# A change to a kernel

A Trainium2 kernel in raw Bass. Each change is traced through the code before it is run; then its result is given, and at the end why.

## The inputs

The reference program's inputs, by name, type and shape:

~~~text
x: float32 [16, 128, 256]
ctx_2048: float32 [16, 128, 256]
g_xattn: float32 [1]
g_ffn: float32 [1]
L0_xattn_theta_w: float32 [64, 128]
L0_xattn_theta_b: float32 [64]
L0_xattn_phi_w: float32 [64, 128]
L0_xattn_phi_b: float32 [64]
L0_xattn_g_w: float32 [64, 128]
L0_xattn_g_b: float32 [64]
L0_xattn_ln_gamma: float32 [64, 256]
L0_xattn_ln_beta: float32 [64, 256]
L0_xattn_out_w: float32 [128, 64]
L0_xattn_out_b: float32 [128]
L0_ffn_w_gate: float32 [1024, 256]
L0_ffn_w_up: float32 [1024, 256]
L0_ffn_w_down: float32 [256, 1024]
~~~

## The kernel

This version passes the check below. Parts that the changes do not touch are left out, as marked.

~~~python
import concourse.bass as bass
from concourse import mybir
from contextlib import ExitStack
def gated_cross_attention_mx_ffn(nc, x, ctx_in, g_xattn, g_ffn, theta_w, theta_b, phi_w, phi_b, g_w, g_b,
                                 ln_gamma, ln_beta, out_w, out_b, w_gate, w_up, w_down, y):
    F32, BF16, I32, FP8 = mybir.dt.float32, mybir.dt.bfloat16, mybir.dt.int32, mybir.dt.float8e4
    ALU, ACT, AX = mybir.AluOpType, mybir.ActivationFunctionType, mybir.AxisListType
    B, D, T = x.shape
    L = theta_w.shape[0]
    I = w_gate.shape[0]
    P = 128
    assert D == P and 2 * L == P and B % 2 == 0 and T == 2 * P
    PAIRS = B // 2
    HT = T // P
    EPS = 1e-5
    MXB = 32
    NB = T // MXB
# ... lines 18 to 20 left out
    EXPONENT = 0x7F800000
    TINY = 2.0 ** -120
    stack = ExitStack()
    with stack:
# ... lines 25 to 28 left out
        nat_tp = sb("nat_tp", [P, D])
        nat_g = sb("nat_g", [L, D])
        nat_ow = sb("nat_ow", [P, 2, L])
        bias_theta = sb("bias_theta", [P, 1])
        bias_phi = sb("bias_phi", [P, 1])
        bias_g = sb("bias_g", [P, L])
        bias_out = sb("bias_out", [P, 1])
        gamma = sb("gamma", [P, T])
        beta = sb("beta", [P, T])
        gates = sb("gates", [P, 2])
        tanh_g = sb("tanh_g", [P, 2])
# ... lines 40 to 48 left out
        xin = [sb(f"xin{s}", [P, 2, T]) for s in range(2)]
        cin = [sb(f"cin{s}", [P, 2, T]) for s in range(2)]
        st1 = sb("st1", [P, 2, 6])
        mv1 = [sb(f"mv1_{s}", [P, 2, 2]) for s in range(2)]
# ... lines 53 to 58 left out
        gx = [sb(f"gx{s}", [P, 2, HT, L]) for s in range(2)]
# ... lines 60 to 62 left out
        prob = [sb(f"prob{s}", [P, 2, HT, T]) for s in range(2)]
        probT = sb("probT", [P, 2, HT, T])
        st2 = sb("st2", [P, 6])
        mv2 = sb("mv2", [P, 2])
        lat_stat = sb("lat_stat", [P, 2])
        mom = [sb(f"mom{s}", [P, 2]) for s in range(2)]
        negvar = sb("negvar", [P, 1])
        ve2 = sb("ve2", [P, 1])
        rstd2 = sb("rstd2", [P, 1])
        lna = sb("lna", [P, T])
        lnb = sb("lnb", [P, T])
        hlat = sb("hlat", [P, T])
        gctx = sb("gctx", [P, 2, T])
        x2 = sb("x2", [P, B, T])
        st3 = sb("st3", [P, 2, 6])
        mv3_pair = sb("mv3_pair", [P, 2, 2])
# ... lines 79 to 83 left out
        wraw = [sb(f"wraw{s}", [P, 3, T]) for s in range(2)]
        wamax = sb("wamax", [P, 3 * NB])
        wpow = sb("wpow", [P, 3 * NB])
        wscale = sb("wscale", [P, 3 * NB])
        wscale16 = [sb(f"wscale16_{s}", [P, 3 * NB], BF16) for s in range(2)]
        wrecip = [sb(f"wrecip{s}", [P, 3 * NB]) for s in range(2)]
        wy = [sb(f"wy{s}", [P, 3 * T]) for s in range(2)]
        wmagic = [sb(f"wmagic{s}", [P, 3 * T]) for s in range(2)]
        wt = sb("wt", [P, 3 * T])
        wq = [sb(f"wq{s}", [P, 3 * T]) for s in range(2)]
        wclip = sb("wclip", [P, 3, MXB, NB], BF16)
        wqb = sb("wqb", [P, 3, MXB, NB], BF16)
# ... lines 96 to 98 left out
        raw = [sb(f"raw{s}", [P, NG * T]) for s in range(2)]
        amax = sb("amax", [P, NG * NB])
        apow = sb("apow", [P, NG * NB])
        ascale = sb("ascale", [P, NG * NB])
        ascale16 = sb("ascale16", [P, NG * NB], BF16)
        arecip = sb("arecip", [P, NG * NB])
        q8 = sb("q8", [P, NG * T], FP8)
        qclip = sb("qclip", [P, NG * T], BF16)
        quant = sb("quant", [P, NG, HT, P], BF16)
        xqT = [sb(f"xqT{s}", [P, 2, HT, P], BF16) for s in range(2)]
        silu = [sb(f"silu{s}", [P, I]) for s in range(2)]
        iqT = [sb(f"iqT{s}", [P, CH, P], BF16) for s in range(2)]
# ... lines 111 to 130 stand in the diff
        c_in = [sem(f"c_in{s}") for s in range(2)]
        w_in = [sem(f"w_in{s}") for s in range(2)]
        y_out = [sem(f"y_out{s}") for s in range(2)]
# ... lines 134 to 137 left out
        ln1_bn, ln1_mv, ln1_ve, ln1_rstd, xn1_ok = sem("ln1_bn"), sem("ln1_mv"), sem("ln1_ve"), sem("ln1_rstd"), sem("xn1_ok")
        ln1_nmean, ln1_shift = sem("ln1_nmean"), sem("ln1_shift")
        theta_mm, phi_mm, g_mm, thph_ok, g_ok = sem("theta_mm"), sem("phi_mm"), sem("g_mm"), sem("thph_ok"), sem("g_ok")
        score_mm, max_ok, exp_ok, rinv_ok, norm_ok = sem("score_mm"), sem("max_ok"), sem("exp_ok"), sem("rinv_ok"), sem("norm_ok")
        probT_mm, probT_ok, pv_mm = sem("probT_mm"), sem("probT_ok"), sem("pv_mm")
        tx_bn, tx_mv, tx_stat, mom_mm, mom_ok, negvar_ok = (
            sem("tx_bn"), sem("tx_mv"), sem("tx_stat"), sem("mom_mm"), sem("mom_ok"), sem("negvar_ok"))
        tx_ve, tx_rstd, lna_ok, lnb_ok, hlat_ok, out_mm = (
            sem("tx_ve"), sem("tx_rstd"), sem("lna_ok"), sem("lnb_ok"), sem("hlat_ok"), sem("out_mm"))
        gctx_ok, x2pre_ok, x2_ok, ln3_bn, ln3_mv = sem("gctx_ok"), sem("x2pre_ok"), sem("x2_ok"), sem("ln3_bn"), sem("ln3_mv")
        w_amax, w_pow, w_scale, w_recip, w_y, w_exp, w_magic = (
            sem("w_amax"), sem("w_pow"), sem("w_scale"), sem("w_recip"), sem("w_y"), sem("w_exp"), sem("w_magic"))
        w_t, w_q, w_clip, w_qb, wT_mm, wT_ok = sem("w_t"), sem("w_q"), sem("w_clip"), sem("w_qb"), sem("wT_mm"), sem("wT_ok")
        ln3_aggr = sem("ln3_aggr")
# ... lines 152 to 159 left out
        class Pair:
            def __init__(self, j, s):
                self.j, self.s, self.k = j, s, 2 * j + s
            def shift(self, n):
                q = self.s + n
                return Pair(self.j + q // 2, q % 2)
            def exists(self):
                return not isinstance(self.k, int) or 0 <= self.k < PAIRS
            def later_than(self, n):
                return not isinstance(self.k, int) or self.k > n
            def up_to(self, n):
                return min(self.k + n + 1, PAIRS) if isinstance(self.k, int) else self.k + n + 1
            def at(self, n, size):
                return slice(n, n + size) if isinstance(n, int) else bass.ds(n, size)
            def one(self):
                return self.at(self.k, 1)
            def half(self):
                return self.at(self.j, 1)
            def batches(self):
                return self.at(2 * self.k, 2)
            def batch(self, b):
                return self.at(2 * self.k + b, 1)
# ... lines 182 to 192 left out
        def both_phases(eng, step_a, step_b):
            each_step(eng, step_a, first=0, last=PAIRS - 1, **LOOP)
            for n in range(2):
                step_a(Pair(PAIRS // 2, n))
                step_b(Pair(0, 0).shift(n - 1))
            each_step(eng, step_b, first=1, last=PAIRS + 1, **LOOP)
        EARLY = PAIRS - 2
        block = stack.enter_context(nc.Block())
        @block.sync
        def _(sp):
            def load_x(q):
                if q.later_than(1):
                    sp.wait_ge(xn1_ok, q.k - 1)
                    sp.wait_ge(x2pre_ok, q.k - 1)
                sp.dma_start(xin[q.s][:], x[q.batches()].rearrange("b d t -> d b t")).then_inc(x_in[q.s], 16)
            def load_ctx(q):
                if q.later_than(1):
                    sp.wait_ge(theta_mm, q.k - 1)
                sp.dma_start(cin[q.s][:], ctx_in[q.batches()].rearrange("b d t -> d b t")).then_inc(c_in[q.s], 16)
            def load_weights(q):
                if q.later_than(1):
                    sp.wait_ge(w_y, q.k - 1)
                for n, w in enumerate((w_gate, w_up)):
                    sp.dma_start(wraw[q.s][:, n, :],
                                 w.rearrange("(c p) h -> p c h", p=P)[:, q.one(), :]).then_inc(w_in[q.s], 16)
                sp.dma_start(wraw[q.s][:, 2, :],
                             w_down[q.s * P:(q.s + 1) * P, :].rearrange("p (c f) -> p c f", f=T)[:, q.half(), :])\
# ... lines 220 to 224 left out
            load_x(Pair(0, 0))
            sp.dma_start(nat_tp[0:L, :], theta_w).then_inc(proj_in, 16)
            sp.dma_start(nat_g[:], g_w).then_inc(proj_in, 16)
            load_ctx(Pair(0, 0))
            load_weights(Pair(0, 0))
            load(Pair(0, 1))
            each_step(sp, load, first=2, last=PAIRS - 1, first_loop=2, loops=(PAIRS - 2) // 2)
            def store(q):
                sp.wait_ge(y_ok, q.k + 1)
                sp.dma_start(y[q.batches()].rearrange("b d t -> d b t"), yout[q.s][:]).then_inc(y_out[q.s], 16)
            each_step(sp, store, first=0, last=PAIRS - 1, first_loop=0, loops=PAIRS // 2)
            for s in range(2):
                sp.wait_ge(y_out[s], 16 * (PAIRS // 2))
        @block.gpsimd
        def _(pool):
# ... lines 240 to 244 left out
                g.affine_select(out=m[:], in_=m[:], compare_op=ALU.not_equal, fill=1.0, base=0,
                                pattern=[[-1, P]], channel_multiplier=1).then_inc(ident_ok, 1)
            g.memset(neg_half[:], -0.5).then_inc(const_ok, 1)
# ... lines 248 to 253 stand in the diff
                g.tensor_tensor(ve1[q.s][:], mv1[q.s][:, :, 1], eps[:, 0:2], ALU.add).then_inc(ln1_ve, 1)
                pool.wait_ge(ln1_ve, q.k + 1)
                g.tensor_tensor(rstd1[q.s][:], ve1[q.s][:], neg_half[:, 0:2], ALU.pow).then_inc(ln1_rstd, 1)
                pool.wait_ge(ln1_nmean, q.k + 1)
                pool.wait_ge(ln1_rstd, q.k + 1)
                g.tensor_tensor(shift1[q.s][:], nmean1[:], rstd1[q.s][:], ALU.mult).then_inc(ln1_shift, 1)
            def rstd_latent(q):
                pool.wait_ge(negvar_ok, q.k + 1)
                g.tensor_tensor(ve2[:], eps[:, 0:1], negvar[:], ALU.subtract).then_inc(tx_ve, 1)
                pool.wait_ge(tx_ve, q.k + 1)
                g.tensor_tensor(rstd2[:], ve2[:], neg_half[:, 0:1], ALU.pow).then_inc(tx_rstd, 1)
            def gated_residual(q):
                g.tensor_scalar(gctx[:], cin[q.s][:], bias_out[:], tanh_g[:, 0:1], ALU.add, ALU.mult).then_inc(gctx_ok, 1)
                pool.wait_ge(gctx_ok, q.k + 1)
                g.tensor_tensor(x2[:, q.batches(), :], gctx[:], xin[q.s][:], ALU.add).then_inc(x2pre_ok, 1)
            def scale_weights(q):
                pool.wait_ge(w_recip, q.k + 1)
                if q.later_than(1):
                    pool.wait_ge(w_magic, q.k - 1)
                g.tensor_tensor(wy[q.s][:].rearrange("p (n w) -> p n w", w=MXB),
                                wraw[q.s][:].rearrange("p m (n w) -> p (m n) w", w=MXB),
                                wrecip[q.s][:].unsqueeze(2).broadcast_to([P, 3 * NB, MXB]), ALU.mult).then_inc(w_y, 1)
            def round_weights(q):
                pool.wait_ge(w_magic, q.k + 1)
                g.tensor_tensor(wt[:], wy[q.s][:], wmagic[q.s][:], ALU.add).then_inc(w_t, 1)
                pool.wait_ge(w_t, q.k + 1)
                if q.later_than(1):
                    pool.wait_ge(w_clip, q.k - 1)
                g.tensor_tensor(wq[q.s][:], wt[:], wmagic[q.s][:], ALU.subtract).then_inc(w_q, 1)
            def step(q):
                if q.exists():
                    pool.wait_ge(c_in[q.s], 16 * (q.j + 1))
# ... lines 286 to 297 stand in the diff
                    rstd_x2(1, slice(0, EARLY))
            def rstd_x2(n, pairs):
                pool.wait_ge(ln3_mv, pairs.stop)
                at = slice(2 * pairs.start, 2 * pairs.stop)
                g.tensor_tensor(nmean3[:, at], mv3[:, at, 0], neg_one[:, at], ALU.mult).then_inc(ln3_nmean, 1)
                g.tensor_tensor(ve3[:, at], mv3[:, at, 1], eps[:, at], ALU.add).then_inc(ln3_ve, 1)
                pool.wait_ge(ln3_ve, n)
                g.tensor_tensor(rstd3[:, at], ve3[:, at], neg_half[:, at], ALU.pow).then_inc(ln3_rstd, 1)
                pool.wait_ge(ln3_nmean, n)
# ... lines 307 to 313 stand in the diff
            rstd_x2(2, slice(EARLY, PAIRS))
# ... lines 315 to 333 stand in the diff
                act.wait_ge(probT_mm, q.k + 1)
                if q.later_than(0):
                    act.wait_ge(pv_mm, q.k)
                s.activation(probT[:], ps_pT, ACT.Copy).then_inc(probT_ok, 1)
            def theta_phi_out(q):
                act.wait_ge(phi_mm, q.k + 1)
                if q.later_than(0):
                    act.wait_ge(score_mm, q.k)
                s.activation(thph[:, 0, :], ps_thph[:, 0, :], ACT.Identity, bias=bias_theta[:])
                s.activation(thph[:, 1, :], ps_thph[:, 1, :], ACT.Identity, bias=bias_phi[:]).then_inc(thph_ok, 1)
            def latent_relu(q):
                act.wait_ge(lnb_ok, q.k + 1)
                if q.later_than(0):
                    act.wait_ge(out_mm, q.k)
                s.activation(hlat[:], lnb[:], ACT.Relu).then_inc(hlat_ok, 1)
            def weights_out(q):
                act.wait_ge(wT_mm, q.k + 1)
                s.activation(wT[:, :, q.one(), :].rearrange("p (b r) c n -> p b r (c n)", b=2),
                             ps_wT_all.rearrange("p b (r n) -> p b r n", n=P), ACT.Copy).then_inc(wT_ok, 1)
            def exps(q):
                act.wait_ge(max_ok, q.k + 1)
                if q.later_than(1):
# ... lines 356 to 361 left out
                last.then_inc(exp_ok, 1)
            def apply_x(q):
                act.wait_ge(ln1_shift, q.k + 1)
                if q.later_than(1):
                    act.wait_ge(g_mm, q.k - 1)
                for b in range(2):
                    last = s.activation(xn1[q.s][:, b, :], xin[q.s][:, b, :], ACT.Identity,
                                        bias=shift1[q.s][:, b:b + 1], scale=rstd1[q.s][:, b:b + 1])
                last.then_inc(xn1_ok, 1)
            def normalise(q):
                act.wait_ge(rinv_ok, q.k + 1)
                for b in range(2):
                    for t in range(HT):
                        c = b * HT + t
                        last = s.activation(prob[q.s][:, b, t, :], prob[q.s][:, b, t, :], ACT.Copy,
# ... lines 377 to 394 stand in the diff
                act.wait_ge(gate_mm, 2 * q.k + t + 1)
                if q.later_than(0):
                    act.wait_ge(inter_ok, 2 * q.k + t - 1)
                s.activation(silu[t][:], ps_gate, ACT.Silu).then_inc(silu_ok, 1)
            def inner_out(q, t):
                act.wait_ge(iqT_mm, 2 * q.k + t + 1)
                if q.later_than(0):
                    act.wait_ge(down_mm, q.k)
                s.activation(iqT[t][:], ps_iT[t], ACT.Copy).then_inc(iqT_ok, 1)
            def tokens_out(q):
                act.wait_ge(xqT_mm, q.k + 1)
                if q.later_than(1):
                    act.wait_ge(up_mm, 2 * q.k - 2)
                s.activation(xqT[q.s][:].rearrange("p t h n -> p (t h) n"), ps_xT, ACT.Copy).then_inc(xqT_ok, 1)
            def apply_x2(q):
                act.wait_ge(ln3_shift, 1 if isinstance(q.k, int) and q.k < EARLY else 2)
                if q.later_than(1):
                    act.wait_ge(q_q8, q.k - 1)
                for b in range(2):
                    last = s.activation(raw[q.s][:, b * T:(b + 1) * T], x2[:, q.batch(b), :].rearrange("p b t -> p (b t)"),
                                        ACT.Identity, bias=shift3[:, q.batch(b)], scale=rstd3[:, q.batch(b)])
# ... lines 416 to 427 left out
            apply_x(Pair(0, 0))
            act.wait_ge(gate_in, 32)
            s.activation(tanh_g[:], gates[:], ACT.Tanh).then_inc(tanh_ok, 1)
            act.wait_ge(bias_in, 64)
            both_phases(act, step_a, step_b)
        @block.vector
        def _(dve):
            v = nc.vector
            v.memset(avg[:], 0.0).then_inc(zeroed_avg, 1)
# ... lines 437 to 457 stand in the diff
                    dve.wait_ge(pv_mm, q.k - 1)
                v.tensor_tensor(gx[q.s][:].rearrange("p b h l -> p (b h) l"), ps_g.rearrange("p (n l) -> p n l", l=L),
                                bias_g[:].unsqueeze(1).broadcast_to([P, 2 * HT, L]), ALU.add).then_inc(g_ok, 1)
            def row_max(q):
                dve.wait_ge(score_mm, q.k + 1)
                v.tensor_reduce(nmax[q.s][:], ps_sc.rearrange("p b a s -> p (b a) s"), AX.X, ALU.max,
                                negate=True).then_inc(max_ok, 1)
            def inverse_power(out, power):
                return v.tensor_scalar(out.bitcast(I32), power.bitcast(I32), -1.0, float(254 << 23), ALU.mult, ALU.add)
            def row_sum_inverse(q):
                dve.wait_ge(exp_ok, q.k + 1)
# ... lines 469 to 522 stand in the diff
                        dve.wait_ge(w_y, w.k - 1)
# ... lines 524 to 575 stand in the diff
                at = XG * T + t * I
                v.tensor_tensor(raw[q.s][:, at:at + I], silu[t][:], ps_up, ALU.mult).then_inc(inter_ok, 1)
            def final(q):
                dve.wait_ge(down_mm, q.k + 1)
                if q.later_than(1):
                    dve.wait_ge(y_out[q.s], 16 * q.j)
                v.scalar_tensor_tensor(yout[q.s][:], ps_dn, tanh_g[:, 1:2], x2[:, q.batches(), :], ALU.mult, ALU.add)\
                 .then_inc(y_ok, 1)
            def quantise(n, x_q, mm_q, i_q, f_q):
                g0 = 0 if x_q.exists() else XG
                g1 = NG if i_q.exists() else XG
                if g1 > g0:
                    g_, nb = g1 - g0, (g1 - g0) * NB
                    blk, el = slice(g0 * NB, g1 * NB), slice(g0 * T, g1 * T)
                    src = raw[n.s][:, el].rearrange("p (n w) -> p n w", w=MXB)
                    if x_q.exists():
                        dve.wait_ge(xn3_ok, x_q.k + 1)
                    if i_q.exists():
                        dve.wait_ge(inter_ok, 2 * i_q.k + 2)
                    v.tensor_reduce(amax[:, blk], src, AX.X, ALU.max, apply_absolute_value=True).then_inc(q_amax, 1)
                    dve.wait_ge(q_amax, n.k + 1)
                    v.tensor_scalar(apow[:, blk].bitcast(I32), amax[:, blk].bitcast(I32), EXPONENT, None,
                                    ALU.bitwise_and).then_inc(q_pow, 1)
                    dve.wait_ge(q_pow, n.k + 1)
                    v.tensor_scalar(ascale[:, blk], apow[:, blk], TINY, 16.0, ALU.max, ALU.mult).then_inc(q_scale, 1)
                    dve.wait_ge(q_scale, n.k + 1)
                    inverse_power(arecip[:, blk], ascale[:, blk]).then_inc(q_recip, 1)
                    dve.wait_ge(q_recip, n.k + 1)
                    v.tensor_scalar(ascale16[:, blk], apow[:, blk], TINY, 16.0, ALU.max, ALU.mult)
                    v.tensor_tensor(q8[:, el].rearrange("p (n w) -> p n w", w=MXB), src,
                                    arecip[:, blk].unsqueeze(2).broadcast_to([P, nb, MXB]), ALU.mult,
# ... lines 607 to 610 left out
                if g1 > g0:
                    v.tensor_scalar(qclip[:, el].rearrange("p (g w n) -> p g n w", g=g_, w=MXB),
                                    q8[:, el].rearrange("p (g n w) -> p g n w", g=g_, w=MXB), 7.5 / 64, -7.5 / 64,
# ... lines 614 to 618 left out
                if g1 > g0:
                    dve.wait_ge(q_clip, n.k + 1)
                    if i_q.later_than(0) and i_q.exists():
                        dve.wait_ge(iqT_mm, 2 * i_q.k)
                    if x_q.later_than(0) and x_q.exists():
                        dve.wait_ge(xqT_mm, x_q.k)
                    v.tensor_tensor(quant[:, g0:g1].rearrange("p g h n -> p g (h n)").rearrange("p g (w n) -> p g w n", w=MXB),
                                    qclip[:, el].rearrange("p (g w n) -> p g w n", g=g_, w=MXB),
                                    ascale16[:, blk].rearrange("p (g n) -> p g n", g=g_).unsqueeze(2)
                                    .broadcast_to([P, g_, MXB, NB]), ALU.mult).then_inc(q_ok, 1)
# ... lines 629 to 636 stand in the diff
            both_phases(dve, step_a, step_b)
        @block.tensor
# ... lines 639 to 645 stand in the diff
            pe.wait_ge(projT_ok, 1)
            pe.wait_ge(avg_ok, 1)
            half = [slice(0, L), slice(L, P)]
            def theta(q):
                pe.wait_ge(c_in[q.s], 16 * (q.j + 1))
                if q.later_than(0):
                    pe.wait_ge(thph_ok, q.k)
                for b in range(2):
                    last = t_.matmul(ps_thph[half[b], 0, :], thetaT, cin[q.s][:, b, :], start=True, stop=True)
                last.then_inc(theta_mm, 1)
            def phi_g(q):
                pe.wait_ge(xn1_ok, q.k + 1)
                for b in range(2):
                    last = t_.matmul(ps_thph[half[b], 1, :], phiT, xn1[q.s][:, b, :], start=True, stop=True)
                last.then_inc(phi_mm, 1)
                if q.later_than(0):
                    pe.wait_ge(g_ok, q.k)
                for b in range(2):
                    for h in range(HT):
                        n = b * HT + h
                        last = t_.matmul(ps_g[:, n * L:(n + 1) * L], xn1[q.s][:, b, h * P:(h + 1) * P], gT,
                                         start=True, stop=True)
                last.then_inc(g_mm, 1)
            def scores(q):
                pe.wait_ge(thph_ok, q.k + 1)
                if q.later_than(0):
                    pe.wait_ge(exp_ok, q.k)
                for t in range(HT):
                    for b in range(2):
                        last = t_.matmul(ps_sc[:, b, t, :], thph[half[b], 0, t * P:(t + 1) * P], thph[half[b], 1, :],
                                         start=True, stop=True)
# ... lines 677 to 686 stand in the diff
                            last = t_.transpose(ps_pT[:, b, h, t * P:(t + 1) * P], prob[q.s][:, b, t, h * P:(h + 1) * P],
                                                ident[:])
                last.then_inc(probT_mm, 1)
# ... lines 690 to 696 stand in the diff
                        last = t_.matmul(ps_tx[half[b], :], gx[q.s][:, b, h, :], probT[:, b, h, :],
                                         start=(h == 0), stop=(h == HT - 1))
                last.then_inc(pv_mm, 1)
            def moments(q):
                pe.wait_ge(tx_stat, q.k + 1)
# ... lines 702 to 715 stand in the diff
                        last = t_.transpose(ps_wT16[2 * m + h], src, ident16[:])
                last.then_inc(wT_mm, 1)
# ... lines 718 to 742 stand in the diff
                last.then_inc(xqT_mm, 1)
            def project(q, t, row, dst, done):
                for n in range(2):
                    for h in range(HT):
                        last = t_.matmul(dst[:, n * 512:(n + 1) * 512], xqT[q.s][:, t, h, :],
                                         wT[:, row + h, n * 4:(n + 1) * 4, :], start=(h == 0), stop=(h == HT - 1))
                last.then_inc(done, 1)
            def gate(q, t):
                pe.wait_ge(xqT_ok, q.k + 1)
                if t or q.later_than(0):
# ... lines 753 to 772 stand in the diff
            def down(q):
# ... lines 774 to 780 stand in the diff
                        g, h = c // 2, c % 2
                        last = t_.matmul(ps_dn[:, t, :], iqT[t][:, c, :], wT[:, 4 + h, 2 * g:2 * g + 2, :],
                                         start=(c == 0), stop=(c == CH - 1))
                last.then_inc(down_mm, 1)
            def step_b(q):
                if q.exists():
                    tokens_transpose(q)
                    gate(q, 0)
# ... lines 789 to 792 left out
                if q.exists():
                    gate(q, 1)
# ... lines 795 to 799 left out
_INS = ["x", "ctx_2048", "g_xattn", "g_ffn", "L0_xattn_theta_w", "L0_xattn_theta_b", "L0_xattn_phi_w", "L0_xattn_phi_b",
# ... lines 801 to 817 left out
~~~

## The check

Each version is built for the chip and then run in the instruction-level simulator with its race detector on. The run must end, and the outputs must be finite and agree with the reference within bounds. A version can fail by a data race, a semaphore race, a deadlock, NaN or inf, wrong values, a read of memory that it has not written, or a refusal by the build. The simulator fills memory that was never written with NaN and refuses most reads of bytes that still belong to an earlier tile.

## Change 1, to the kernel above

~~~diff
--- before.py
+++ after.py
@@ -111,20 +111,20 @@
         yout = [sb(f"yout{s}", [P, 2, T]) for s in range(2)]
         ps = stack.enter_context(nc.psum_tensor("ps", [P, 8, 512], F32))
         ps_thph = ps[:, 0, :].rearrange("p (a t) -> p a t", a=2)
-        ps_g = ps[:, 7, 0:T]
+        ps_g = ps[:, 1, 0:T]
         ps_tx = ps[:, 6, 0:T]
         ps_sc = ps[:, 2:4, :].rearrange("p b (a s) -> p b a s", a=HT)
         ps_pT = ps[:, 4:6, :].rearrange("p b (a t) -> p b a t", a=HT)
-        ps_out = ps[:, 4:6, 0:T]
-        ps_mom = ps[:, 6, T:T + 2]
+        ps_mom = ps[:, 7, 0:2]
+        ps_out = ps[:, 6:8, T:2 * T]
         ps_wT16 = [ps[:, 4 + m // 3, 320:512].bitcast(BF16)[:, (m % 3) * P:(m % 3 + 1) * P] for m in range(6)]
         ps_wT_all = ps[:, 4:6, 320:512].bitcast(BF16)
         ps_projT = ps[:, 4, 0:5 * L]
-        ps_gate = ps[:, 0:2, :].rearrange("p b n -> p (b n)")
-        ps_up = ps[:, 2:4, :].rearrange("p b n -> p (b n)")
+        ps_gate = ps[:, 2:4, :].rearrange("p b n -> p (b n)")
+        ps_up = ps[:, 6:8, :].rearrange("p b n -> p (b n)")
         ps_iT = [ps[:, 4 + t, :].bitcast(BF16).rearrange("p (c n) -> p c n", n=P) for t in range(2)]
-        ps_xT = ps[:, 7, 0:T].bitcast(BF16).rearrange("p (c n) -> p c n", n=P)
-        ps_dn = ps[:, 6, :].rearrange("p (t h) -> p t h", t=2)
+        ps_xT = ps[:, 0, 0:T].bitcast(BF16).rearrange("p (c n) -> p c n", n=P)
+        ps_dn = ps[:, 1, :].rearrange("p (t h) -> p t h", t=2)
         proj_in, param_in, gate_in = sem("proj_in"), sem("param_in"), sem("gate_in")
         bias_in, bias_g_in = sem("bias_in"), sem("bias_g_in")
         x_in = [sem(f"x_in{s}") for s in range(2)]
@@ -248,6 +248,12 @@
             g.memset(eps[:], EPS).then_inc(const_ok, 1)
             g.memset(neg_one[:], -1.0).then_inc(const_ok, 1)
             pool.wait_ge(const_ok, 3)
+            for n, gate in enumerate((g_xattn, g_ffn)):
+                pool.dma_start(gates[:, n:n + 1], gate.partition_broadcast(P)).then_inc(gate_in, 16)
+            halves = [slice(0, L), slice(L, P)]
+            for half in halves:
+                pool.dma_start(bias_theta[half, :], theta_b.unsqueeze(1)).then_inc(bias_in, 16)
+                pool.dma_start(bias_phi[half, :], phi_b.unsqueeze(1)).then_inc(bias_in, 16)
             def rstd_x(q):
                 pool.wait_ge(ln1_mv, q.k + 1)
                 g.tensor_tensor(nmean1[:], mv1[q.s][:, :, 0], neg_one[:, 0:2], ALU.mult).then_inc(ln1_nmean, 1)
@@ -286,12 +292,11 @@
                     pool.wait_ge(x_in[q.s], 16 * (q.j + 1))
                 if q.shift(-2).exists():
                     rstd_latent(q.shift(-2))
-                if q.exists():
-                    gated_residual(q)
                 if q.shift(1).exists():
                     rstd_x(q.shift(1))
                 if q.exists():
                     round_weights(q)
+                    gated_residual(q)
                 if q.shift(1).exists():
                     scale_weights(q.shift(1))
                 if isinstance(q.k, int) and q.k == PAIRS - 1:
@@ -307,7 +312,12 @@
                 pool.wait_ge(ln3_rstd, n)
                 g.tensor_tensor(shift3[:, at], nmean3[:, at], rstd3[:, at], ALU.mult).then_inc(ln3_shift, 1)
             rstd_x(Pair(0, 0))
+            pool.dma_start(bias_g[:], g_b.partition_broadcast(P)).then_inc(bias_g_in, 16)
+            pool.dma_start(bias_out[:], out_b.unsqueeze(1)).then_inc(param_in, 16)
             scale_weights(Pair(0, 0))
+            for half in halves:
+                pool.dma_start(gamma[half, :], ln_gamma).then_inc(param_in, 16)
+                pool.dma_start(beta[half, :], ln_beta).then_inc(param_in, 16)
             pool.wait_ge(param_in, 16 * N_PARAM)
             pool.wait_ge(tanh_ok, 1)
             each_step(pool, step, **A_STEPS)
@@ -315,19 +325,8 @@
         @block.scalar
         def _(act):
             s = nc.scalar
-            for dst, src in ((nat_tp[L:P, :], phi_w), (nat_ow[:, 0, :], out_w), (nat_ow[:, 1, :], out_w)):
-                act.dma_start(dst, src).then_inc(proj_in, 16)
-            halves = [slice(0, L), slice(L, P)]
-            for half in halves:
-                act.dma_start(bias_theta[half, :], theta_b.unsqueeze(1)).then_inc(bias_in, 16)
-                act.dma_start(bias_phi[half, :], phi_b.unsqueeze(1)).then_inc(bias_in, 16)
-            act.dma_start(bias_g[:], g_b.partition_broadcast(P)).then_inc(bias_g_in, 16)
-            for n, gate in enumerate((g_xattn, g_ffn)):
-                act.dma_start(gates[:, n:n + 1], gate.partition_broadcast(P)).then_inc(gate_in, 16)
-            act.dma_start(bias_out[:], out_b.unsqueeze(1)).then_inc(param_in, 16)
-            for half in halves:
-                act.dma_start(gamma[half, :], ln_gamma).then_inc(param_in, 16)
-                act.dma_start(beta[half, :], ln_beta).then_inc(param_in, 16)
+            act.dma_start(nat_tp[L:P, :], phi_w).then_inc(proj_in, 16)
+            act.dma_start(nat_ow[:], out_w.unsqueeze(1).broadcast_to([P, 2, L])).then_inc(proj_in, 16)
             act.wait_ge(projT_mm, 1)
             s.activation(projT[:], ps_projT, ACT.Copy).then_inc(projT_ok, 1)
             def probT_out(q):
@@ -377,18 +376,18 @@
                                             scale=rinv[q.s][:, c:c + 1])
                 last.then_inc(norm_ok, 1)
             def step_a(q):
+                if q.exists():
+                    theta_phi_out(q)
                 if q.shift(-2).exists():
-                    weights_out(q.shift(-2))
-                if q.exists():
-                    theta_phi_out(q)
+                    latent_relu(q.shift(-2))
                 if q.shift(-1).exists():
                     probT_out(q.shift(-1))
-                if q.shift(-2).exists():
-                    latent_relu(q.shift(-2))
                 if q.exists():
                     exps(q)
                 if q.shift(1).exists():
                     apply_x(q.shift(1))
+                if q.shift(-2).exists():
+                    weights_out(q.shift(-2))
                 if q.exists():
                     normalise(q)
             def silu_out(q, t):
@@ -437,21 +436,6 @@
             dve.wait_ge(zeroed_avg, 1)
             v.memset(avg[0:L, 0:L], 1.0 / L)
             v.memset(avg[L:P, L:P], 1.0 / L).then_inc(avg_ok, 1)
-            def stats_x(q, magic):
-                if q.exists():
-                    if q.later_than(0):
-                        dve.wait_ge(ln1_mv, q.k)
-                    dve.wait_ge(x_in[q.s], 16 * (q.j + 1))
-                    for b in range(2):
-                        last = v.bn_stats(st1[:, b, :], xin[q.s][:, b, :])
-                    last.then_inc(ln1_bn, 1)
-                    dve.wait_ge(ln1_bn, q.k + 1)
-                if magic.exists():
-                    weight_exponent(magic)
-                if q.exists():
-                    for b in range(2):
-                        last = v.bn_aggr(mv1[q.s][:, b, :], st1[:, b, :])
-                    last.then_inc(ln1_mv, 1)
             def g_out(q):
                 dve.wait_ge(g_mm, q.k + 1)
                 if q.later_than(1):
@@ -469,54 +453,92 @@
                 if q.later_than(1):
                     dve.wait_ge(norm_ok, q.k - 1)
                 v.reciprocal(rinv[q.s][:], rsum[q.s][:]).then_inc(rinv_ok, 1)
-            def latent_moments(q):
-                dve.wait_ge(mom_mm, q.k + 1)
-                v.tensor_copy(mom[q.s][:], ps_mom).then_inc(mom_ok, 1)
-                dve.wait_ge(mom_ok, q.k + 1)
-                m = mom[q.s]
-                v.tensor_scalar(negvar[:], m[:, 0:1], m[:, 0:1], m[:, 1:2], ALU.mult, ALU.subtract).then_inc(negvar_ok, 1)
-            def latent_norm(q):
-                v.scalar_tensor_tensor(lna[:], ps_tx, mom[q.s][:, 0:1], gamma[:], ALU.subtract, ALU.mult).then_inc(lna_ok, 1)
-                dve.wait_ge(lna_ok, q.k + 1)
-                dve.wait_ge(tx_rstd, q.k + 1)
-                if q.later_than(0):
-                    dve.wait_ge(hlat_ok, q.k)
-                v.scalar_tensor_tensor(lnb[:], lna[:], rstd2[:], beta[:], ALU.mult, ALU.add).then_inc(lnb_ok, 1)
-            def inverse_power(out, power):
-                return v.tensor_scalar(out.bitcast(I32), power.bitcast(I32), -1.0, float(254 << 23), ALU.mult, ALU.add)
-            def stats_and_scales(w, c, l, r):
+            def before_scores(x_q, w, l, g):
+                if x_q.exists():
+                    if x_q.later_than(0):
+                        dve.wait_ge(ln1_mv, x_q.k)
+                    dve.wait_ge(x_in[x_q.s], 16 * (x_q.j + 1))
+                    for b in range(2):
+                        last = v.bn_stats(st1[:, b, :], xin[x_q.s][:, b, :])
+                    last.then_inc(ln1_bn, 1)
+                if l.exists():
+                    m = mom[l.s]
+                    dve.wait_ge(mom_mm, l.k + 1)
+                    v.tensor_copy(m[:], ps_mom).then_inc(mom_ok, 1)
+                if w.exists():
+                    magic = wmagic[w.s][:]
+                    dve.wait_ge(w_y, w.k + 1)
+                    if w.later_than(1):
+                        dve.wait_ge(w_q, w.k - 1)
+                    v.tensor_scalar(magic.bitcast(I32), wy[w.s][:].bitcast(I32), EXPONENT, None, ALU.bitwise_and)\
+                     .then_inc(w_exp, 1)
+                if x_q.exists():
+                    dve.wait_ge(ln1_bn, x_q.k + 1)
+                if l.exists():
+                    dve.wait_ge(mom_ok, l.k + 1)
+                    v.tensor_scalar(negvar[:], m[:, 0:1], m[:, 0:1], m[:, 1:2], ALU.mult, ALU.subtract)\
+                     .then_inc(negvar_ok, 1)
+                if x_q.exists():
+                    for b in range(2):
+                        last = v.bn_aggr(mv1[x_q.s][:, b, :], st1[:, b, :])
+                    last.then_inc(ln1_mv, 1)
+                if w.exists():
+                    dve.wait_ge(w_exp, w.k + 1)
+                    v.tensor_scalar(magic, magic, 1.0, 1.5 * 2.0 ** 22, ALU.max, ALU.mult).then_inc(w_magic, 1)
+                if l.exists():
+                    v.scalar_tensor_tensor(lna[:], ps_tx, m[:, 0:1], gamma[:], ALU.subtract, ALU.mult).then_inc(lna_ok, 1)
+                if g.exists():
+                    g_out(g)
+                if l.exists():
+                    dve.wait_ge(lna_ok, l.k + 1)
+                    dve.wait_ge(tx_rstd, l.k + 1)
+                    if l.later_than(0):
+                        dve.wait_ge(hlat_ok, l.k)
+                    v.scalar_tensor_tensor(lnb[:], lna[:], rstd2[:], beta[:], ALU.mult, ALU.add).then_inc(lnb_ok, 1)
+            def after_scores(g, f, w, l, r):
+                if g.exists():
+                    row_max(g)
+                if r.exists():
+                    pair = x2[:, r.batches(), :]
+                    dve.wait_ge(out_mm, r.k + 1)
+                    dve.wait_ge(x2pre_ok, r.k + 1)
+                    v.scalar_tensor_tensor(pair, ps_out, tanh_g[:, 0:1], pair, ALU.mult, ALU.add).then_inc(x2_ok, 1)
+                if f.exists():
+                    dve.wait_ge(w_q, f.k + 1)
+                    v.tensor_scalar(wclip[:].rearrange("p m w n -> p w m n"),
+                                    wq[f.s][:].rearrange("p (m n w) -> p w m n", m=3, w=MXB), 6.0, -6.0,
+                                    ALU.min, ALU.max).then_inc(w_clip, 1)
+                if r.exists():
+                    dve.wait_ge(x2_ok, r.k + 1)
                 if w.exists():
                     dve.wait_ge(w_in[w.s], 48 * (w.j + 1))
                     v.tensor_reduce(wamax[:], wraw[w.s][:].rearrange("p m (n w) -> p (m n) w", w=MXB), AX.X, ALU.max,
                                     apply_absolute_value=True).then_inc(w_amax, 1)
-                if l.exists():
-                    dve.wait_ge(pv_mm, l.k + 1)
-                    v.bn_stats(st2[:], ps_tx).then_inc(tx_bn, 1)
+                if f.exists():
+                    dve.wait_ge(w_clip, f.k + 1)
+                    if f.later_than(0):
+                        dve.wait_ge(wT_mm, f.k)
+                    v.tensor_tensor(wqb[:], wclip[:],
+                                    wscale16[f.s][:].rearrange("p (m n) -> p m n", m=3).unsqueeze(2)
+                                    .broadcast_to([P, 3, MXB, NB]), ALU.mult).then_inc(w_qb, 1)
                 if w.exists():
                     dve.wait_ge(w_amax, w.k + 1)
                     v.tensor_scalar(wpow[:].bitcast(I32), wamax[:].bitcast(I32), EXPONENT, None, ALU.bitwise_and)\
                      .then_inc(w_pow, 1)
-                if c.exists():
-                    row_sum_inverse(c)
-                if l.exists():
-                    dve.wait_ge(tx_bn, l.k + 1)
+                if r.exists():
+                    for b in range(2):
+                        last = v.bn_stats(st3[:, b, :], x2[:, r.batch(b), :].rearrange("p b t -> p (b t)"))
+                    last.then_inc(ln3_bn, 1)
+                if g.exists():
+                    row_sum_inverse(g)
                 if w.exists():
                     dve.wait_ge(w_pow, w.k + 1)
                     v.tensor_scalar(wscale[:], wpow[:], TINY, 0.25, ALU.max, ALU.mult).then_inc(w_scale, 1)
                 if l.exists():
-                    v.bn_aggr(mv2[:], st2[:]).then_inc(tx_mv, 1)
+                    dve.wait_ge(pv_mm, l.k + 1)
+                    v.bn_stats(st2[:], ps_tx).then_inc(tx_bn, 1)
                 if r.exists():
-                    dve.wait_ge(out_mm, r.k + 1)
-                    dve.wait_ge(x2pre_ok, r.k + 1)
-                    pair = x2[:, r.batches(), :]
-                    v.scalar_tensor_tensor(pair, ps_out, tanh_g[:, 0:1], pair, ALU.mult, ALU.add).then_inc(x2_ok, 1)
-                if l.exists():
-                    dve.wait_ge(tx_mv, l.k + 1)
-                    v.tensor_copy(lat_stat[:, 0:1], mv2[:, 0:1])
-                    v.scalar_tensor_tensor(lat_stat[:, 1:2], mv2[:, 0:1], mv2[:, 0:1], mv2[:, 1:2], ALU.mult, ALU.add)\
-                     .then_inc(tx_stat, 1)
-                if r.exists():
-                    dve.wait_ge(x2_ok, r.k + 1)
+                    dve.wait_ge(ln3_bn, r.k + 1)
                 if w.exists():
                     dve.wait_ge(w_scale, w.k + 1)
                     if w.later_than(1):
@@ -524,52 +546,25 @@
                     inverse_power(wrecip[w.s][:], wscale[:]).then_inc(w_recip, 1)
                 if r.exists():
                     for b in range(2):
-                        last = v.bn_stats(st3[:, b, :], x2[:, r.batch(b), :].rearrange("p b t -> p (b t)"))
-                    last.then_inc(ln3_bn, 1)
-                    dve.wait_ge(ln3_bn, r.k + 1)
+                        last = v.bn_aggr(mv3_pair[:, b, :], st3[:, b, :])
+                    last.then_inc(ln3_aggr, 1)
+                if l.exists():
+                    dve.wait_ge(tx_bn, l.k + 1)
                 if w.exists():
                     v.tensor_scalar(wscale16[w.s][:], wpow[:], TINY, 0.25, ALU.max, ALU.mult)
+                if l.exists():
+                    v.bn_aggr(mv2[:], st2[:]).then_inc(tx_mv, 1)
                 if r.exists():
-                    for b in range(2):
-                        last = v.bn_aggr(mv3_pair[:, b, :], st3[:, b, :])
-                    last.then_inc(ln3_aggr, 1)
                     dve.wait_ge(ln3_aggr, r.k + 1)
                     v.tensor_copy(mv3[:, r.batches(), :], mv3_pair[:]).then_inc(ln3_mv, 1)
-            def weight_exponent(q):
-                dve.wait_ge(w_y, q.k + 1)
-                if q.later_than(1):
-                    dve.wait_ge(w_q, q.k - 1)
-                v.tensor_scalar(wmagic[q.s][:].bitcast(I32), wy[q.s][:].bitcast(I32), EXPONENT, None, ALU.bitwise_and)\
-                 .then_inc(w_exp, 1)
-            def weight_magic(q):
-                m = wmagic[q.s][:]
-                dve.wait_ge(w_exp, q.k + 1)
-                v.tensor_scalar(m, m, 1.0, 1.5 * 2.0 ** 22, ALU.max, ALU.mult).then_inc(w_magic, 1)
-            def weight_finish(q):
-                dve.wait_ge(w_q, q.k + 1)
-                v.tensor_scalar(wclip[:].rearrange("p m w n -> p w m n"),
-                                wq[q.s][:].rearrange("p (m n w) -> p w m n", m=3, w=MXB), 6.0, -6.0,
-                                ALU.min, ALU.max).then_inc(w_clip, 1)
-                dve.wait_ge(w_clip, q.k + 1)
-                if q.later_than(0):
-                    dve.wait_ge(wT_mm, q.k)
-                v.tensor_tensor(wqb[:], wclip[:],
-                                wscale16[q.s][:].rearrange("p (m n) -> p m n", m=3).unsqueeze(2)
-                                .broadcast_to([P, 3, MXB, NB]), ALU.mult).then_inc(w_qb, 1)
+                if l.exists():
+                    dve.wait_ge(tx_mv, l.k + 1)
+                    v.tensor_copy(lat_stat[:, 0:1], mv2[:, 0:1])
+                    v.scalar_tensor_tensor(lat_stat[:, 1:2], mv2[:, 0:1], mv2[:, 0:1], mv2[:, 1:2], ALU.mult, ALU.add)\
+                     .then_inc(tx_stat, 1)
             def step_a(q):
-                if q.shift(-2).exists():
-                    latent_moments(q.shift(-2))
-                stats_x(q.shift(1), q)
-                if q.shift(-2).exists():
-                    latent_norm(q.shift(-2))
-                if q.exists():
-                    g_out(q)
-                if q.exists():
-                    row_max(q)
-                    weight_magic(q)
-                if q.shift(-1).exists():
-                    weight_finish(q.shift(-1))
-                stats_and_scales(q.shift(1), q, q.shift(-1), q.shift(-2))
+                before_scores(q.shift(1), q, q.shift(-2), q)
+                after_scores(q, q.shift(-1), q.shift(1), q.shift(-1), q.shift(-2))
             def inner(q, t):
                 dve.wait_ge(silu_ok, 2 * q.k + t + 1)
                 dve.wait_ge(up_mm, 2 * q.k + t + 1)
@@ -629,8 +624,8 @@
             def step_b(q):
                 quantise(q.shift(1), q.shift(1), q, q.shift(-1), q.shift(-2))
             none = Pair(-1, 0)
-            stats_x(Pair(0, 0), none)
-            stats_and_scales(Pair(0, 0), none, none, none)
+            before_scores(Pair(0, 0), none, none, none)
+            after_scores(none, none, Pair(0, 0), none, none)
             dve.wait_ge(bias_g_in, 16)
             dve.wait_ge(param_in, 16 * N_PARAM)
             dve.wait_ge(tanh_ok, 1)
@@ -639,7 +634,7 @@
         def _(pe):
             t_ = nc.tensor
             pe.wait_ge(ident_ok, 2)
-            pe.wait_ge(proj_in, 16 * 5)
+            pe.wait_ge(proj_in, 16 * 4)
             t_.transpose(ps_projT[:, 0:2 * L], nat_tp[:], ident[:])
             t_.transpose(ps_projT[:, 2 * L:3 * L], nat_g[:], ident[0:L, 0:L])
             t_.transpose(ps_projT[:, 3 * L:5 * L], nat_ow[:].rearrange("p a l -> p (a l)"), ident[:]).then_inc(projT_mm, 1)
@@ -677,10 +672,10 @@
                 last.then_inc(score_mm, 1)
             def prob_transpose(q):
                 pe.wait_ge(norm_ok, q.k + 1)
-                if q.later_than(0):
-                    pe.wait_ge(wT_ok, q.k)
-                if q.later_than(1):
-                    pe.wait_ge(x2_ok, q.k - 1)
+                if q.later_than(1):
+                    pe.wait_ge(wT_ok, q.k - 1)
+                elif q.later_than(0):
+                    pe.wait_ge(probT_ok, q.k)
                 for b in range(2):
                     for t in range(HT):
                         for h in range(HT):
@@ -690,7 +685,9 @@
             def values(q):
                 pe.wait_ge(probT_ok, q.k + 1)
                 pe.wait_ge(g_ok, q.k + 1)
-                if q.later_than(0):
+                if q.later_than(1):
+                    pe.wait_ge(x2_ok, q.k - 1)
+                elif q.later_than(0):
                     pe.wait_ge(lna_ok, q.k)
                 for b in range(2):
                     for h in range(HT):
@@ -702,14 +699,14 @@
                 t_.matmul(ps_mom, avg[:], lat_stat[:], start=True, stop=True).then_inc(mom_mm, 1)
             def out_proj(q):
                 pe.wait_ge(hlat_ok, q.k + 1)
-                pe.wait_ge(probT_ok, q.up_to(1))
+                if q.later_than(0):
+                    pe.wait_ge(x2_ok, q.k)
                 for b in range(2):
                     last = t_.matmul(ps_out[:, b, :], outT[half[b], :], hlat[half[b], :], start=True, stop=True)
                 last.then_inc(out_mm, 1)
             def weights_transpose(q):
                 pe.wait_ge(w_qb, q.k + 1)
-                if q.later_than(0):
-                    pe.wait_ge(x2_ok, q.k)
+                pe.wait_ge(probT_ok, q.up_to(1))
                 for m in range(3):
                     for h in range(2):
                         src = wqb[:, m, h * MXB // 2:(h + 1) * MXB // 2, :].rearrange("p w n -> p (w n)")
@@ -718,25 +715,24 @@
             def step_a(q):
                 if q.exists():
                     theta(q)
+                    phi_g(q)
+                if q.shift(-2).exists():
+                    moments(q.shift(-2))
+                if q.exists():
+                    scores(q)
+                if q.shift(-2).exists():
+                    out_proj(q.shift(-2))
+                if q.shift(-1).exists():
+                    prob_transpose(q.shift(-1))
+                    values(q.shift(-1))
                 if q.shift(-2).exists():
                     weights_transpose(q.shift(-2))
-                    moments(q.shift(-2))
-                if q.exists():
-                    phi_g(q)
-                if q.shift(-1).exists():
-                    prob_transpose(q.shift(-1))
-                if q.exists():
-                    scores(q)
-                if q.shift(-1).exists():
-                    values(q.shift(-1))
-                if q.shift(-2).exists():
-                    out_proj(q.shift(-2))
             def tokens_transpose(q):
                 pe.wait_ge(q_ok, q.k + 1)
                 if q.later_than(0):
                     pe.wait_ge(xqT_ok, q.k)
                 else:
-                    pe.wait_ge(g_ok, PAIRS)
+                    pe.wait_ge(thph_ok, PAIRS)
                 for b in range(2):
                     for h in range(HT):
                         last = t_.transpose(ps_xT[:, b * HT + h, :], quant[:, b, h, :], ident16[:])
@@ -753,20 +749,18 @@
                     pe.wait_ge(silu_ok, 2 * q.k + t)
                 else:
                     pe.wait_ge(wT_ok, CH)
-                    pe.wait_ge(thph_ok, PAIRS)
+                    pe.wait_ge(exp_ok, PAIRS)
                 project(q, t, 0, ps_gate, gate_mm)
             def up(q, t):
                 if t or q.later_than(0):
                     pe.wait_ge(inter_ok, 2 * q.k + t)
                 else:
-                    pe.wait_ge(exp_ok, PAIRS)
+                    pe.wait_ge(x2_ok, PAIRS)
                 project(q, t, 2, ps_up, up_mm)
             def inner_transpose(q, t):
                 pe.wait_ge(q_ok, q.k + 3)
                 if q.later_than(0):
                     pe.wait_ge(iqT_ok, 2 * q.k)
-                else:
-                    pe.wait_ge(x2_ok, PAIRS)
                 for c in range(CH):
                     last = t_.transpose(ps_iT[t][:, c, :], quant[:, XG + t * GRP + c // HT, c % HT, :], ident16[:])
                 last.then_inc(iqT_mm, 1)
@@ -774,7 +768,7 @@
                 if q.later_than(0):
                     pe.wait_ge(y_ok, q.k)
                 else:
-                    pe.wait_ge(lna_ok, PAIRS)
+                    pe.wait_ge(g_ok, PAIRS)
                 for t in range(2):
                     pe.wait_ge(iqT_ok, 2 * q.k + t + 1)
                     for c in range(CH):
~~~

### Trace

1. The hunks in the diff's order.
 - PSUM map: ps_g to bank 1, ps_mom to bank 7 columns 0:2, ps_out to banks 6-7 columns 256:512, gate to 2-3, up to 6-7, xT to 0, dn to 1. ps_tx stays in bank 6 columns 0:256, and pT/wT16 in banks 4-5.
 - Pool: parameter DMAs move here (gate_in, bias_in, bias_g_in, param_in); gated_residual goes after round_weights.
 - ACT: two proj_in DMAs remain; step_a is reordered, with weights_out late.
 - DVE: phase A is rewritten as before_scores and after_scores.
 - PE: proj_in count 4; new waits in prob_transpose, values, out_proj and weights_transpose; new step_a order; new hand-off waits into phase B.

2. DMA counts. SP gives proj_in two increments and ACT two, so `16 * 4` is met exactly. Pool gives gate_in 32, bias_in 64, bias_g_in 16, and param_in 1+2+2 = 5 DMAs, the same five ACT had. The `out_w.unsqueeze(1).broadcast_to([P, 2, L])` DMA repeats its source only, which the Trainium skill's DMA page allows. Closed.

3. Does the start deadlock? The DVE prologue does stats for x(0), then wamax(0) through wrecip(0), needing only x_in and w_in. Pool rstd_x(0) and scale_weights(0) follow from those. ACT apply_x(0) needs ln1_shift, and tanh needs gate_in from DMAs issued earlier on Pool. All are met.

4. A middle step, q=4. PE order: theta(4), phi_g(4), moments(2), scores(4), out_proj(2), prob_transpose(3), values(3), weights_transpose(2). DVE: mom copy(2), magic(4), lna(2), g_out(4), lnb(2), row_max(4), x2(2), wclip(3), wqb(3), row sums(4), stats of tx(3). ACT: thph(4), relu(2), probT(3), exps(4), apply_x(5), weights_out(2), normalise(4).
 Is there a cycle? moments(2) needs tx_stat 3, from DVE step 3. lnb(2) needs tx_rstd, which follows negvar(2). out_proj(2) needs relu(2). wqb(3) waits wT_mm>=3, which is weights_transpose(2); that needs probT_ok 4, and probT_out(3) stands before exps(4) on ACT. prob_transpose(3) needs wT_ok>=2 and norm_ok 4, both from ACT step 3. No cycle.

5. Banks 4-5. prob_transpose(p) waits `wT_ok, q.k - 1`, so weights_out(p-2) is done, and weights_transpose(p-2) had itself waited for probT_ok p. For p=1, `probT_ok, q.k` covers pT(0). weights_transpose(r) waits `q.up_to(1)`, so probT_out(r+1) is done.
 At the last step q=PAIRS+1 no prob_transpose runs, so can weights_transpose(PAIRS-1) overwrite what weights_out(PAIRS-2) reads? out_proj(PAIRS-1), earlier on PE, waits hlat_ok PAIRS. That relu follows weights_out(PAIRS-2) on ACT's strict FIFO queue, and its increment fires on completion. Closed.

6. Bank 7. moments(q-2) writes columns 0:2 after `pe.wait_ge(tx_stat, q.k + 1)`. tx_stat(q-2) is the end of DVE step q-1, after x2(q-3) read ps_out. out_proj(q-2) writes columns 256:512 after hlat(q-2), which follows the mom copy. Closed.

7. Bank 6, bytes. values(p) overwrites ps_tx(p-1), while lna(p-1) reads it. The old wait `lna_ok, q.k` is gone for p>1, but out_proj(p-1) precedes values(p) on PE and its hlat wait stands behind lnb(p-1) and lna(p-1). Bytes are ordered. out_proj(p-1) also runs only after lna(p-1), so its write does not meet the ps_tx read.

8. Bank 6 as a bank: can values(p) write while DVE reads ps_out(p-1) from the same bank? At q=4, out_proj(2) writes banks 6 and 7 and raises out_mm to 3. DVE then runs `v.scalar_tensor_tensor(pair, ps_out, ...)` for pair 2, reading bank 6 columns 256:512 on all 128 partitions, and raises x2_ok to 3. PE goes on to values(3), which writes bank 6 columns 0:256 in all four quadrants. Its waits are probT_ok 4, g_ok 4 and `pe.wait_ge(x2_ok, q.k - 1)` = 2.

9. x2_ok 2 covers pairs 0 and 1 only. out_proj(2) had already waited for the same 2, so the wait in values adds nothing. Does another chain order x2(2) first? probT_ok 4 comes from ACT after prob_transpose(3), whose inputs norm_ok 4 and wT_ok 2 belong to step 3. g_ok 4 is DVE step 3. None follows x2(2). At p=1, `lna_ok, 1` likewise does not cover x2(0).
 The PSUM page says a TensorE write and a VectorE read in one bank and quadrant collide even at disjoint columns, and asks for semaphore guards by bank. No such order exists here.

10. How likely is actual overlap? After out_mm the DVE read of 512 columns takes well under a microsecond, while PE must do eight transposes and ACT must copy 1024 columns before values. In time they probably miss each other. A detector working from ordering would object; one working from coincident times or from bytes alone would not. The earlier weights_transpose waited `x2_ok, q.k` though its columns 320:512 never meet ps_out columns 0:256, so the passing design orders whole banks.

11. Phase B hand-offs. xT in bank 0 waits thph_ok PAIRS; gate in 2-3 waits exp_ok PAIRS, which follows row_max; up in 6-7 waits x2_ok PAIRS; dn in bank 1 waits g_ok PAIRS. iT in banks 4-5 lost its x2_ok wait, but gate's earlier `wT_ok, CH` on PE stands before it. These close, taking CH as the passing code's count of pairs.

12. SBUF. wscale16(q+1) shares a slot with wscale16(q-1), but wqb(q-1) reads it earlier in the same DVE step, and before the write DVE waits for w_pow and w_scale of q+1, raised by DVE instructions issued after wqb. lat_stat(q-1) is rewritten after mom_mm(q-2). negvar(q-2) follows the tx_rstd(q-3) wait. mv1 for q+1 follows the w_y(q) wait, which is after Pool's rstd_x(q-1). xin is released by x2pre_ok.

13. Weighing: deadlock, counts and byte hazards close. One access stays open: values(p) writes bank 6 with no order against the x2 read of ps_out(p-1) in that bank, from p=1 on. The forecast is a PSUM bank conflict reported as a race, with doubt because bytes are disjoint and the likely timing keeps the two apart.

Verdict before the run: it fails with a data race (chance of passing: 39 in 100).

### Result

The version failed with a data race.

~~~text
PsumBankConflict: PSUM bank conflict (core 0): PE WRITE(ps) and the earlier DVE READ(ps) both use PSUM bank 6, partitions 0-31, and nothing orders them: the earlier instruction is DVE instruction #59 and engine PE is only synchronized with DVE instructions through #57.
Prior Instruction I-935 : DVE TensorScalarPtr wait:S[x2pre_ok]>=1 out=[dt.float32@x2_set:[[4096, 128], [1, 512]]] in=[dt.float32@ps_set+3328:[[4096, 128], [512, 2], [1, 256]], dt.float32@tanh_g_set:[[2, 128], [1, 1]], dt.float32@x2_set:[[4096, 128], [1, 512]]] op0=AluOpType.mult reverse0=False op1=AluOpType.add reverse1=False apply_transpose=False is_tensor_scalar_addr=False is_scalar_tensor_tensor=True is_tensor_tensor_scan=False negate_second_output=False  update:S[x2_ok]++1
Current Instruction I-1612 :  PE Matmult wait:S[lna_ok]>=1 out=[dt.float32@ps_set+3072:[[4096, 64], [1, 256]]] in=[dt.float32@probT_set:[[1024, 128], [1, 256]], dt.float32@gx1_set:[[256, 128], [1, 64]]] start_tensor_calc=True stop_tensor_calc=False tile_size=(128, 64) tile_position=(0, 0) 
~~~

## Trying a fix

Steps 8 and 9 found this. The read is x2(0) at `ps_set+3328`, bank 6 column 256; the write is values(1) at 3072, column 0, guarded only by `lna_ok` 1. The repair must make values(p) wait for x2_ok p, at every p above 0.

~~~diff
--- before.py
+++ after.py
@@ -686,8 +686,6 @@
                 pe.wait_ge(probT_ok, q.k + 1)
                 pe.wait_ge(g_ok, q.k + 1)
-                if q.later_than(1):
-                    pe.wait_ge(x2_ok, q.k - 1)
-                elif q.later_than(0):
-                    pe.wait_ge(lna_ok, q.k)
+                if q.later_than(0):
+                    pe.wait_ge(x2_ok, q.k)
                 for b in range(2):
                     for h in range(HT):
~~~

x2_ok q.k counts the read of ps_out(q.k-1); lna of that pair stands earlier on DVE and is waited for there, so dropping `lna_ok` loses nothing. The new risk is a cycle, but out_proj(p-1) precedes values(p) on PE, and x2(p-1) precedes the pv_mm and wT_mm waits of its DVE step. The other printed bank hand-offs appear ordered. A second fault in an SBUF slot or a left-out line remains possible. Chance of passing: 88 in 100.

The patched version passed the check.

The run confirms that the patch cures the fault in the simulator; the patched version was not run on a chip. It gives up the overlap of `values(p)` with x2(p-1), and the new bank map stays.

Two statements need correcting. `lna_ok` is not the only guard: `probT_ok` and `g_ok` waits stand there too, without covering x2(0). Not every `pv_mm` wait follows x2: `dve.wait_ge(pv_mm, q.k - 1)` in `g_out` comes first, but needs only `values(q-2)`, an earlier PE step.

## Why change 1 failed

The rule comes from the PSUM page of the Trainium skill: TensorE and VectorE must be kept apart by bank and quadrant, disjoint columns included.

In the first kernel `ps_out` lay in banks 4-5, where `prob_transpose` and `weights_transpose` waited on `x2_ok`. The `lna_ok` wait in `values` then had only the DVE reads of `ps_tx` and `ps_mom` in bank 6 to cover.

On a chip a true overlap would corrupt the read and raise an error. Eight transposes and an ACT copy stand between, so whether the two meet in time is not run.

The trace in hindsight. The forecast was right. Steps 8 and 9 decided it, and both hold: bank 6 is shared, and neither branch of the wait in `values` reaches the read of the previous pair.

The result settles step 10's doubt: the checker objects to missing order at disjoint columns. That step's "In time they probably miss each other" stays an estimate, not run. Step 11 rested partly on left-out lines, for the value of `CH` and the middle of the phase B order. The trace named no second fault, and the patched version passed.

To carry over. When a change moves PSUM regions so that two share a bank, list every VectorE or ScalarE access to that bank and check that it is ordered against every access by another engine to the same bank and quadrant, even where the columns are disjoint.
